# A change to a kernel

A Trainium2 kernel in Tile. Each change is traced through the code before it is run; then its result is given, and at the end why.

## The inputs

From the reference program:

~~~python
kernel_name = 'mk_recurrent_d2_jaxref_r8_99eb28'
~~~

The reference program's inputs, by name, type and shape:

~~~text
L0_attn_x: float32 [1, 2048, 128]
L0_attn_w_qkv: float32 [128, 384]
L0_attn_w_out: float32 [128, 128]
L0_attn_b_out: float32 [128]
L0_attn_gamma: float32 [128]
L0_attn_beta: float32 [128]
L0_ffn_attention_mask: float32 [4, 1, 512, 512]
L0_ffn_position_ids: int32 [4, 512]
L0_ffn_router_w: float32 [128, 1]
L0_ffn_router_b: float32 [1]
L0_ffn_wq: float32 [128, 128]
L0_ffn_wk: float32 [128, 128]
L0_ffn_wv: float32 [128, 128]
L0_ffn_wo: float32 [128, 128]
L0_ffn_w1: float32 [128, 512]
L0_ffn_w2: float32 [512, 128]
L0_ffn_ln1: float32 [128]
L0_ffn_ln2: float32 [128]
L1_attn_W_Q: float32 [16, 128, 64]
L1_attn_W_K: float32 [16, 128, 64]
L1_attn_W_V: float32 [16, 128, 64]
L1_attn_W_O: float32 [16, 64, 128]
L1_attn_b_Q: float32 [16, 64]
L1_attn_b_K: float32 [16, 64]
L1_attn_b_V: float32 [16, 64]
L1_attn_b_O: float32 [128]
L1_ffn_w_gate: int32 [384, 128]
L1_ffn_w_up: int32 [384, 128]
L1_ffn_w_down: int32 [128, 384]
~~~

## The kernel

This version passes the check below. Parts that the changes do not touch are left out, as marked.

~~~python
import math
from contextlib import ExitStack
from fractions import Fraction
import concourse.bass as bass
import concourse.tile as tile
from concourse import mybir
from concourse._compat import with_exitstack
from concourse.masks import make_identity
F32 = mybir.dt.float32
F32R = mybir.dt.float32r
BF16 = mybir.dt.bfloat16
I32 = mybir.dt.int32
U32 = mybir.dt.uint32
AF = mybir.ActivationFunctionType
ALU = mybir.AluOpType
AX = mybir.AxisListType
PSUM = bass.MemoryType.PSUM
DRAM = bass.MemoryType.DRAM
P = 128
S = 2048
D = 128
NC = S // P
NQ = S // 512
H = 16
HD0 = 8
G = 4
KSEL = 256
KC = KSEL - 1
SM = 512
NP = 8
NHB = 3
NS = 6
NEG = -1.0e30
MAGIC = 1.5 * 2.0**23
TWO_PI = 2 * Fraction(
    31415926535897932384626433832795028841971693993751, 10**49
)
def _parts(value, bits, n):
    out = []
    for _ in range(n):
        lsb = Fraction(2) ** (math.frexp(float(value))[1] - bits)
        part = round(value / lsb) * lsb
        out.append(float(part))
        value -= part
    return out
# ... lines 46 to 51 left out
):
    nc = tc.nc
    ctx.enter_context(nc.allow_non_contiguous_dma(reason="small weights and rows of sums"))
    const = ctx.enter_context(tc.tile_pool(name="const", bufs=1))
    small = ctx.enter_context(tc.tile_pool(name="small", bufs=4))
    ident = const.tile([P, P], F32, name="ident")
    make_identity(nc, ident)
    ident_b = const.tile([P, P], BF16, name="ident_b")
    nc.vector.tensor_copy(ident_b, ident)
    def row_load(name, n):
        t = const.tile([P, n], F32, name=f"row_{name}")
        nc.sync.dma_start(out=t, in_=a[name].partition_broadcast(P))
        return t
    def rsqrt(dst, v, n):
        y = small.tile([P, n], F32, tag="rs_y")
        t = small.tile([P, n], F32, tag="rs_t")
        nc.scalar.activation(y, v, AF.Sqrt)
        nc.vector.reciprocal(y, y)
        nc.vector.tensor_tensor(t, y, y, ALU.mult)
        nc.vector.tensor_tensor(t, t, v, ALU.mult)
        nc.vector.tensor_scalar(t, t, -0.5, 1.5, ALU.mult, ALU.add)
        nc.vector.tensor_tensor(dst, y, t, ALU.mult)
    def layernorm(src, dst, n):
        st = small.tile([P, n, 6], F32, tag="ln_st")
        mv = small.tile([P, n, 2], F32, tag="ln_mv")
# ... lines 77 to 79 left out
        v = small.tile([P, n], F32, tag="ln_v")
        r = small.tile([P, n], F32, tag="ln_r")
# ... lines 82 to 87 left out
    xin = const.tile([P, NC, D], F32, name="xin")
    xn1T = const.tile([P, S], F32, name="xn1T")
# ... lines 90 to 94 left out
def transposed(nc, psum, ident, src, dst, tag):
    t = psum.tile([P, 4, P], F32, tag=tag, bufs=NS)
    for i, s in enumerate(src):
        nc.tensor.transpose(t[:, i, :], s, ident)
    n = len(src)
    nc.vector.tensor_copy(dst, t[:, :n, :].rearrange("p a b -> p (a b)"))
@with_exitstack
def layer0(ctx, tc, a, const, small, ident, xin, xn1T, row_load, rsqrt, layernorm):
    nc = tc.nc
    keep = ctx.enter_context(tc.tile_pool(name="l0", bufs=1))
    ps = ctx.enter_context(tc.tile_pool(name="l0_ps", bufs=2, space=PSUM))
    w_qkv = keep.tile([P, 4, G, 3, HD0], F32, name="w_qkv")
# ... lines 107 to 109 left out
    w_k = keep.tile([P, G, 4, 4, HD0], F32, name="w_k")
    w_q = keep.tile([P, G, 4, 4, HD0], F32, name="w_q")
    for i in range(4):
        for t, dst in ((1, w_k), (0, w_q)):
# ... lines 114 to 116 left out
    prow = keep.tile([P, 1], I32, name="prow")
    nc.gpsimd.iota(prow, pattern=[[0, 1]], base=0, channel_multiplier=1)
    lows = []
    for n, bit in (("k", 16), ("q", 8)):
        b = small.tile([P, 1], I32, tag="low_bit")
        nc.vector.tensor_scalar(b, prow, bit, None, ALU.bitwise_and)
        f = keep.tile([P, 1], F32, name=f"low_{n}")
# ... lines 124 to 126 left out
    w_v = keep.tile([P, H, HD0], F32, name="w_v")
    nc.gpsimd.tensor_copy(w_v, w_qkv[:, :, :, 2, :].rearrange("p a b d -> p (a b) d"))
    wo_pad = keep.tile([P, G, D], F32, name="wo_pad")
# ... lines 130 to 136 left out
    router_w = keep.tile([P, 1], F32, name="router_w")
    nc.scalar.dma_start(out=router_w, in_=a["router_w"])
    router_b = row_load("router_b", 1)
    spread = keep.tile([4, P], F32, name="spread")
    nc.gpsimd.memset(spread, 1.0)
    for lo, step in ((0, 1), (31, -1)):
# ... lines 143 to 146 left out
    xne = keep.tile([P, NC, 132], F32, name="xne")
    xnT = keep.tile([P, S], F32, name="xnT")
# ... lines 149 to 154 left out
    g0 = keep.tile([P, NC, D], F32, name="g0")
    rb = ctx.enter_context(tc.tile_pool(name="rb", bufs=1))
    rw = ctx.enter_context(tc.tile_pool(name="rw", bufs=2))
    dram = ctx.enter_context(tc.tile_pool(name="rb_dram", bufs=1, space=DRAM))
    at = ctx.enter_context(tc.tile_pool(name="at", bufs=1))
    aw = ctx.enter_context(tc.tile_pool(name="aw", bufs=2))
# ... lines 161 to 169 left out
):
    nc = tc.nc
    scale = 1.0 / math.sqrt(HD0)
    KB = (P, KC - P)
    def bank(shape):
        return ps.tile(shape, F32, tag="s", bufs=NS, name="t")
    wqkv = rb.tile([P, 3, D], F32, name="r_wqkv")
    for t, n in enumerate(("wq", "wk", "wv")):
        nc.sync.dma_start(out=wqkv[:, t, :], in_=a[n])
    wo = rb.tile([P, D], F32, name="r_wo")
    nc.sync.dma_start(out=wo, in_=a["wo"])
    w1 = rb.tile([P, 512], F32, name="r_w1")
    nc.sync.dma_start(out=w1, in_=a["w1"])
    w2 = rb.tile([P, 4, D], F32, name="r_w2")
# ... lines 184 to 186 left out
    pos = rb.tile([P, NC], I32, name="r_pos")
    nc.sync.dma_start(out=pos, in_=a["pos"])
    tok = rb.tile([P, 512], F32, name="tok")
# ... lines 190 to 193 left out
    before = rb.tile([P, P], F32, name="before")
# ... lines 195 to 199 left out
    last = rb.tile([P, P], F32, name="last")
# ... lines 201 to 210 left out
    rwb = rb.tile([P, P], F32, name="rwb")
    nc.vector.tensor_copy(rwb, router_w.to_broadcast([P, P]))
    wrow = rb.tile([P, S], F32, tag="wrow_qkT", name="wrow")
# ... lines 214 to 219 left out
    wcol = rb.tile([P, NC], F32, name="wcol")
    for i in range(NQ):
        own = rw.tile([P, 4, P], F32, tag="own")
# ... lines 223 to 231 left out
    junk = rb.tile([P, S], BF16, tag="junk_mrows", name="junk")
    cnt = rb.tile([P, 3, NC], F32, name="cnt")
# ... lines 234 to 236 left out
        lo = c * P
# ... lines 238 to 252 left out
    rank = rb.tile([P, NC], F32, name="rank")
    nc.vector.tensor_reduce(rank, cnt.rearrange("p a c -> p c a"), AX.X, ALU.add)
    xs = rb.tile([P, 2, 131], F32, name="xs")
    xs_ps = ps.tile([P, 2, 131], F32, tag="acc1", bufs=1, name="xs_ps")
    nc.vector.memset(xs_ps, 0.0)
    for c in range(NC):
        hot = rw.tile([P, KSEL], F32, tag="hot", bufs=2)
# ... lines 260 to 269 left out
    thr = small.tile([P, 1], F32, tag="thr")
# ... lines 271 to 273 left out
    unsel = rb.tile([P, NC], F32, name="unsel")
    nc.vector.tensor_scalar(unsel, wcol, thr, None, ALU.is_le)
    clamped = small.tile([P, 2], F32, tag="clamped")
    nc.vector.tensor_scalar(clamped, xs[:, :, 129], float(SM - 1), None, ALU.min)
    idx = rb.tile([P, 2], U32, name="idx")
    nc.vector.tensor_copy(idx, clamped)
    mcols = rb.tile([P, 2, SM], F32, tag="mcols_f1", name="mcols")
# ... lines 281 to 285 left out
    mrows = rb.tile([P, 4, KSEL], F32, tag="junk_mrows", name="mrows")
# ... lines 287 to 291 left out
    mdram = dram.tile([SM, KSEL], F32, name="mdram")
    nc.sync.dma_start(out=mdram.rearrange("(i p) k -> p i k", p=P), in_=mrows)
    msel = rb.tile([P, 2, KSEL], F32, name="msel")
# ... lines 295 to 300 left out
    inv = rb.tile([P, 4], F32, name="inv")
    for i in range(4):
        nc.gpsimd.memset(inv[:, i : i + 1], 10000.0 ** (-i / 4.0))
    ang = rb.tile([P, 2, 4], F32, name="ang")
# ... lines 305 to 311 left out
    C = _parts(big, 7, 6)
    T = _parts(TWO_PI, 12, 3)
    def turns(dst, src, period):
        nc.vector.tensor_scalar(dst, src, 1.0 / float(period), MAGIC, ALU.mult, ALU.add)
        nc.vector.tensor_scalar(dst, dst, MAGIC, None, ALU.subtract)
    def take(dst, k, part):
        nc.vector.scalar_tensor_tensor(dst, k, -part, dst, ALU.mult, ALU.add)
    k1 = rb.tile([P, 8], F32, name="k1")
    k2 = rb.tile([P, 2, 8], F32, name="k2")
    two = rb.tile([P, 2, 8], F32, name="two")
# ... lines 322 to 341 left out
    sincos = rb.tile([P, 2, 2, 4], F32, name="sincos")
    nc.scalar.activation(sincos.rearrange("p t b i -> p t (b i)"), two, AF.Sin)
    def rmsnorm(src, gain, dst):
        sq = rw.tile([P, 2, D], F32, tag="sq", bufs=1)
        ss = small.tile([P, 2], F32, tag="ss")
# ... lines 347 to 350 left out
        v = small.tile([P, 2], F32, tag="rms_v")
        rr = small.tile([P, 2], F32, tag="rms_r")
# ... lines 353 to 359 left out
    hn = rb.tile([P, 2, D], F32, tag="hn", name="hn")
    rmsnorm(xs, ln1, hn)
    hnT = rb.tile([P, KSEL], F32, tag="turned", name="hnT")
    transposed(nc, ps, ident, [hn[:, 0, :], hn[:, 1, :]], hnT, "s")
    yield
    v = rb.tile([P, 2, D], F32, name="r_v")
    qkT = rb.tile([P, 2, G, KSEL], F32, tag="wrow_qkT", name="qkT")
    for b in range(2):
# ... lines 368 to 372 left out
        qkv = rw.tile([P, 3 * D], F32, tag="qkv", bufs=1)
        nc.scalar.copy(qkv, t)
        nc.gpsimd.tensor_copy(v[:, b, :], qkv[:, 2 * D :])
        qk = rw.tile([P, 2 * H, 32], F32, tag="qk", bufs=1)
        nc.gpsimd.memset(qk, 0.0)
        heads = qkv[:, : 2 * D].rearrange("p (h d) -> p h d", d=HD0)
        lo, hi = heads[:, :, 0:4], heads[:, :, 4:8]
        sin = sincos[:, 0, b, :].unsqueeze(1).to_broadcast([P, 2 * H, 4])
        cos = sincos[:, 1, b, :].unsqueeze(1).to_broadcast([P, 2 * H, 4])
        u = rw.tile([P, 2 * H, 4], F32, tag="rope")
# ... lines 383 to 385 left out
        u = rw.tile([P, 2 * H, 4], F32, tag="rope")
# ... lines 387 to 389 left out
        for s in range(2):
            t = bank([P, G, P])
            for g in range(G):
                h0 = s * H + 4 * g
                nc.tensor.transpose(
                    t[:, g, :], qk[:, h0 : h0 + 4, :].rearrange("p h d -> p (h d)"), ident
                )
            nc.scalar.copy(qkT[:, s, :, b * P : (b + 1) * P], t)
        yield
    total = rb.tile([P, 2, H], F32, name="total")
    rtot = rb.tile([P, 2, H], F32, name="rtot")
    o = rb.tile([P, 2, D], F32, name="r_o")
    pr, prT = {}, {}
    def head_scores(h):
        g, j = h // 4, h % 4
        rows = slice(32 * j, 32 * j + HD0)
        t = bank([P, 2, KSEL])
        for b in range(2):
            nc.tensor.matmul(
                t[:, b, :], qkT[rows, 0, g, b * P : (b + 1) * P], qkT[rows, 1, g, :],
                start=True, stop=True,
            )
        sc = rw.tile([P, 2, KC], F32, tag="sc")
        nc.vector.scalar_tensor_tensor(
            sc, t[:, :, :KC], scale, msel[:, :, :KC], ALU.mult, ALU.add
        )
        top = small.tile([P, 2], F32, tag="top")
        nc.vector.tensor_reduce(top, sc, AX.X, ALU.max, negate=True)
        p = pr[h] = rw.tile([P, 2, KSEL], F32, tag="pr", name="pr")
        nc.gpsimd.memset(p[:, :, KC:], 0.0)
# ... lines 420 to 424 left out
    def head_turned(h):
        t = bank([P, 2, 2, P])
        for b in range(2):
            for kb in range(2):
                nc.tensor.transpose(t[:, b, kb, :], pr[h][:, b, kb * P : (kb + 1) * P], ident)
        prT[h] = rw.tile([P, 2, 2, P], F32, tag="prT", bufs=3, name="prT")
        nc.vector.tensor_copy(prT[h], t)
    def heads_weighed(hs):
        lo, n = hs[0], len(hs)
        t = bank([P, 2, n, HD0])
        for h in hs:
            for b in range(2):
                for kb in range(2):
                    m = KB[kb]
                    nc.tensor.matmul(
                        t[:, b, h - lo, :],
                        prT[h][:m, b, kb, :],
                        v[:m, kb, h * HD0 : (h + 1) * HD0],
                        start=(kb == 0),
                        stop=(kb == 1),
                    )
        nc.vector.reciprocal(rtot[:, :, lo : lo + n], total[:, :, lo : lo + n])
        nc.vector.tensor_tensor(
            o[:, :, lo * HD0 : (lo + n) * HD0].rearrange("p b (h d) -> p b h d", d=HD0),
            t,
            rtot[:, :, lo : lo + n].unsqueeze(3).to_broadcast([P, 2, n, HD0]),
            ALU.mult,
        )
    for h in range(H + 3):
        if h >= 4 and h % 2 == 0:
            heads_weighed([h - 4, h - 3])
        if 2 <= h < H + 2:
# ... lines 457 to 460 left out
    oT = rb.tile([P, KSEL], F32, tag="turned", name="oT")
    transposed(nc, ps, ident, [o[:, 0, :], o[:, 1, :]], oT, "s")
    yield
    t = bank([P, 2, D])
    for b in range(2):
        nc.tensor.matmul(t[:, b, :], oT[:, b * P : (b + 1) * P], wo, start=True, stop=True)
    y = rb.tile([P, 2, D], F32, name="r_y")
    nc.vector.tensor_tensor(y, t, xs[:, :, 0:D], ALU.add)
    yield
    hn2 = rb.tile([P, 2, D], F32, tag="hn", name="hn2")
    rmsnorm(y, ln2, hn2)
    hn2T = rb.tile([P, KSEL], F32, tag="turned", name="hn2T")
    transposed(nc, ps, ident, [hn2[:, 0, :], hn2[:, 1, :]], hn2T, "s")
    yield
    f1 = rb.tile([P, 4, KSEL], F32, tag="mcols_f1", name="f1")
    for i in range(2):
        t = bank([P, 2, KSEL])
        for f in range(2):
            fb = 2 * i + f
            nc.tensor.matmul(
                t[:, f, :], w1[:, fb * P : (fb + 1) * P], hn2T, start=True, stop=True
            )
        nc.scalar.activation(f1[:, 2 * i : 2 * i + 2, :], t, AF.Gelu_apprx_tanh)
    yield
    t = bank([P, 2, D])
    for b in range(2):
        for fb in range(4):
# ... lines 488 to 490 left out
            )
    nc.vector.tensor_tensor(y, y, t, ALU.add)
    proc = rb.tile([P, 2, D], F32, name="proc")
    for b in range(2):
        nc.vector.tensor_scalar(proc[:, b, :], y[:, b, :], xs[:, b, 128:129], None, ALU.mult)
    yield
    at = small.tile([P, 2, NQ], F32, tag="at")
    for i in range(NQ):
        nc.vector.tensor_scalar(at[:, :, i], xs[:, :, 129], 512.0 * i, None, ALU.subtract)
    for i in range(NQ):
        place = [rw.tile([P, 512], F32, tag="own", name=f"place{b}") for b in range(2)]
        for b in range(2):
            nc.vector.tensor_scalar(place[b], tok, at[:, b, i : i + 1], None, ALU.is_equal)
        t = bank([P, 4, D])
        for c4 in range(4):
            for b in range(2):
                n = KB[b]
                nc.tensor.matmul(
                    t[:, c4, :], place[b][:n, c4 * P : (c4 + 1) * P], proc[:n, b, :],
                    start=(b == 0), stop=(b == 1),
                )
        for c4 in range(4):
            c = 4 * i + c4
            nc.vector.scalar_tensor_tensor(
                g0[:, c, :], xne[:, c, 0:D], unsel[:, c : c + 1], t[:, c4, :],
                ALU.mult, ALU.add,
            )
        gi = g0[:, 4 * i : 4 * i + 4, :]
        nc.scalar.activation(gi, gi, AF.Silu)
        yield
def relu_attention(
    tc, at, aw, small, ps, ident, weights, lows, wo_pad, spread, b_out, gamma, beta,
    xin, xne, xnT, g0, xn1T, layernorm, routed,
):
# ... lines 525 to 528 left out
    def split(dst, t, low):
        high = aw.tile([P, 512], F32R, tag="high")
        nc.scalar.copy(high, t)
        nc.vector.scalar_tensor_tensor(dst, high, low, t, ALU.mult, ALU.add)
    def bank(shape):
        return ps.tile(shape, F32, tag="s", bufs=NS, name="t")
    kT = at.tile([P, G, S], F32R, name="kT")
    va = at.tile([P, NC, H, HD0 + 1], F32, name="va")
    nc.gpsimd.memset(va[:, :, :, HD0 : HD0 + 1], 1.0)
    next(routed)
    for i in range(NQ):
        for g in range(G):
            t = bank([P, 512])
            nc.tensor.matmul(
                t, w_k[:, g, :, :, :].rearrange("p a b d -> p (a b d)"),
                xnT[:, 512 * i : 512 * i + 512], start=True, stop=True,
            )
            split(kT[:, g, 512 * i : 512 * i + 512], t, low_k)
    wv = w_v.rearrange("p h d -> p (h d)")
    for i in range(NQ):
        t = bank([P, 4, P])
        for n in range(4):
            c = 4 * i + n
            nc.tensor.matmul(t[:, n, :], xnT[:, c * P : (c + 1) * P], wv, start=True, stop=True)
        nc.scalar.copy(
            va[:, 4 * i : 4 * i + 4, :, 0:HD0], t.rearrange("p c (h d) -> p c h d", d=HD0)
        )
    last = [None]
    def in_turn(ins):
        if last[0] is not None:
            tc.add_manual_dep(
                ins.ins, last[0].name,
                mybir.DependencyInfo(mybir.DependencyClass.NoSync, mybir.DependencyReason.DATA),
                reason="the order of the steps",
            )
        last[0] = ins.ins
    acc = [ps.tile([P, 512], F32, tag="acc0", bufs=1, name="acc0"), None]
    nc.vector.memset(acc[0], 0.0)
    qTs, on = {}, {}
    def queries(qc):
        for g in range(G):
            t = bank([P, 512])
            w = w_q[:, g, :, :, :].rearrange("p a b d -> p (a b d)")
            nc.tensor.matmul(t, w, xnT[:, 512 * qc : 512 * qc + 512], start=True, stop=True)
            qTs[qc, g] = aw.tile([P, 512], F32R, tag="qT", bufs=5, name=f"qT_{qc}_{g}")
            split(qTs[qc, g], t, low_q)
    def scores(n, busy):
        qc, g, kb = n // 64, n // 16 % 4, n % 16
        r = []
        for j in range(4):
            rows = slice(32 * j, 32 * j + 32)
            t = bank([P, 512])
            in_turn(nc.tensor.matmul(
                t, kT[rows, g, kb * P : (kb + 1) * P], qTs[qc, g][rows, :],
                start=True, stop=True,
            ))
            rt = aw.tile([P, 512], F32, tag="relu", bufs=8, name="rt")
            if (9 * (4 * n + j) % 16 < 9) if busy == 0 else (j + 1) % 4 >= busy - 1:
                nc.scalar.activation(rt, t, AF.Relu, scale=scale)
            else:
                nc.vector.tensor_scalar(rt, t, scale, 0.0, ALU.mult, ALU.max)
            r.append(rt)
        return r
    def products(n, r):
        g, kb = n // 16 % 4, n % 16
        for j in range(4):
            in_turn(nc.tensor.matmul(
                acc[g % 2][32 * j : 32 * j + HD0 + 1, :],
                va[:, kb, 4 * j + g, :],
                r[j],
                start=(kb == 0),
                stop=(kb == NC - 1),
            ))
    def sums_of(qc, g):
        if g == 0:
            on[qc] = aw.tile([P, G, 512], F32, tag="on", bufs=1, name=f"on_{qc}")
        nc.scalar.copy(on[qc][:, g, :], acc[g % 2])
        sums = small.tile([P, 16], F32, tag="sums")
        for j in range(4):
            nc.sync.dma_start(
                out=sums[32 * j : 32 * j + 32, :],
                in_=on[qc][32 * j + HD0 : 32 * j + HD0 + 1, g, :],
            )
        nc.vector.tensor_scalar(sums, sums, 1e-6, None, ALU.add)
        nc.vector.reciprocal(sums, sums)
        rinv = aw.tile([4, 512], F32, tag="rinv", bufs=1, name="rinv")
        nc.sync.dma_start(out=rinv, in_=sums)
        return rinv
    def divided(qc, g, rinv):
        t = bank([P, 512])
        nc.tensor.matmul(t, spread, rinv, start=True, stop=True)
        nc.vector.tensor_tensor(on[qc][:, g, :], on[qc][:, g, :], t, ALU.mult)
    def gated(qc):
        t = bank([P, 4, D])
        for c4 in range(4):
            for g in range(G):
                nc.tensor.matmul(
                    t[:, c4, :], on[qc][:, g, c4 * P : (c4 + 1) * P], wo_pad[:, g, :],
                    start=(g == 0), stop=(g == G - 1),
                )
        cs = slice(4 * qc, 4 * qc + 4)
        y = aw.tile([P, 4, D], F32, tag="y", bufs=1)
        nc.vector.tensor_tensor(y, t, xne[:, cs, 0:D], ALU.add)
        nc.vector.tensor_tensor(y, y, b_out.unsqueeze(1).to_broadcast([P, 4, D]), ALU.add)
        yl = [y[:, c, :] for c in range(4)]
        layernorm(yl, yl, 4)
        nc.vector.tensor_tensor(y, y, gamma.unsqueeze(1).to_broadcast([P, 4, D]), ALU.mult)
        nc.vector.tensor_tensor(y, y, beta.unsqueeze(1).to_broadcast([P, 4, D]), ALU.add)
        nc.vector.tensor_tensor(y, y, g0[:, cs, :], ALU.mult)
        nc.vector.tensor_tensor(xin[:, cs, :], y, xin[:, cs, :], ALU.add)
        layernorm([xin[:, 4 * qc + c, :] for c in range(4)], yl, 4)
        transposed(nc, ps, ident, yl, xn1T[:, 512 * qc : 512 * qc + 512], "s")
    n_steps = NQ * G * NC
    todo = {}
    def plan(n, f, *args):
        todo.setdefault(min(n, n_steps + 1), []).append((f, args))
    queries(0)
    for qc in range(1, NQ):
        plan(64 * qc - 12, queries, qc)
    going = True
    held = None
    for n in range(n_steps + 1):
        if going:
            going = next(routed, "end") != "end"
        if n == 13:
            acc[1] = ps.tile([P, 512], F32, tag="acc1", bufs=1, name="acc1")
            nc.vector.memset(acc[1], 0.0)
        r = scores(n, 0 if not going else 1 if n < 13 else 2) if n < n_steps else None
        if held is not None:
            products(*held)
            m = held[0]
            if m % 16 == 15:
                qc, g = m // 64, m // 16 % 4
                rinv = sums_of(qc, g)
                plan(m + 6, divided, qc, g, rinv)
                if g == G - 1:
                    plan(m + 8, gated, qc)
        held = (n, r)
        for f, args in todo.pop(n, []):
            f(*args)
    for f, args in todo.pop(n_steps + 1, []):
        f(*args)
@with_exitstack
def layer1(ctx, tc, a, const, small, ident, ident_b, x1, xn1T, row_load, out):
    nc = tc.nc
    lw = ctx.enter_context(tc.tile_pool(name="l1", bufs=1))
    ps = ctx.enter_context(tc.tile_pool(name="l1_ps", bufs=2, space=PSUM))
    HID = NHB * P
    W = {}
    for n in ("W_Q", "W_K", "W_V"):
        W[n] = lw.tile([P, NP * P], F32, name=f"w_{n}")
        nc.sync.dma_start(out=W[n], in_=a[n])
    nc.vector.tensor_scalar(W["W_Q"], W["W_Q"], 0.125, None, ALU.mult)
    W_O = lw.tile([P, NP, D], F32, name="w_W_O")
    nc.sync.dma_start(out=W_O, in_=a["W_O"].rearrange("n p m -> p n m"))
    b_q = lw.tile([P, NP], F32, name="b_q")
    nc.sync.dma_start(out=b_q, in_=a["b_Q"])
    nc.vector.tensor_scalar(b_q, b_q, 0.125, None, ALU.mult)
    b_k = lw.tile([P, NP], F32, name="b_k")
    nc.sync.dma_start(out=b_k, in_=a["b_K"])
    b_v = row_load("b_V", NP * P)
    b_o = row_load("b_O", D)
    g1 = lw.tile([P, NC, D], F32, name="g1")
    acc = lw.tile([P, NC, D], F32, name="acc")
    mask_q = lw.tile([P, P], F32, name="mask_q")
# ... lines 694 to 699 left out
    fw = tc.tile_pool(name="l1_f", bufs=1)
    f_pool = fw.__enter__()
    for n, shape in (("w_gate", [P, HID]), ("w_up", [P, HID]), ("w_down", [P, NHB, D])):
        wi = f_pool.tile(shape, I32, tag="wi")
        src = a[n] if n != "w_down" else a[n].rearrange("(b p) m -> p b m", p=P)
        nc.sync.dma_start(out=wi, in_=src)
        ffn[n] = f_pool.tile(shape, F32, name=f"f_{n}")
        nc.vector.tensor_scalar(ffn[n], wi, 1.0 / 127.0, None, ALU.mult)
    for i in range(NQ):
        cols = slice(512 * i, 512 * i + 512)
        hT = f_pool.tile([P, NHB, 512], F32, tag="hT")
        for hb in range(NHB):
            hs = slice(hb * P, (hb + 1) * P)
            t = ps.tile([P, 2, 512], F32, tag="s")
            nc.tensor.matmul(t[:, 0, :], ffn["w_gate"][:, hs], xn1T[:, cols], start=True, stop=True)
            nc.tensor.matmul(t[:, 1, :], ffn["w_up"][:, hs], xn1T[:, cols], start=True, stop=True)
            nc.scalar.activation(hT[:, hb, :], t[:, 0, :], AF.Silu)
            nc.vector.tensor_tensor(hT[:, hb, :], hT[:, hb, :], t[:, 1, :], ALU.mult)
        t = ps.tile([P, 4, D], F32, tag="m", bufs=1)
        for c4 in range(4):
            for hb in range(NHB):
                nc.tensor.matmul(
                    t[:, c4, :], hT[:, hb, c4 * P : (c4 + 1) * P], ffn["w_down"][:, hb, :],
                    start=(hb == 0), stop=(hb == NHB - 1),
                )
        nc.scalar.activation(g1[:, 4 * i : 4 * i + 4, :], t, AF.Silu)
    fw.__exit__(None, None, None)
    wk = ctx.enter_context(tc.tile_pool(name="l1_w", bufs=2))
    K, V, Q, M, Z, ZS, WIDE = {}, {}, {}, {}, {}, {}, {}
    z = ps.tile([P, 2, 2, P], F32, tag="z", bufs=1, name="z")
    def half(e):
        return slice(64 * e, 64 * e + 64)
    def bank():
        return ps.tile([P, 4, P], F32, tag="m", bufs=1, name="m")
    def keys(pr, i):
        ws = slice(pr * P, (pr + 1) * P)
        h, lo = i // 2, 512 * (i % 2)
        if lo == 0:
            for e in range(2):
                K[pr, h, e] = wk.tile([P, 1024], F32R, tag="k", bufs=6, name=f"k_{pr}_{h}_{e}")
        t = bank().rearrange("p a b -> p (a b)")
        nc.tensor.matmul(
            t, W["W_K"][:, ws], xn1T[:, 512 * i : 512 * i + 512], start=True, stop=True
        )
        parts = []
        for e in range(2):
            k = K[pr, h, e][:, lo : lo + 512]
            parts.append((k[half(1 - e), :], t[half(e), :], b_k[half(e), pr : pr + 1], k[half(e), :]))
        return split(parts)
    def split(parts):
        for low, t, b, high in parts:
            nc.scalar.activation(high, t, AF.Identity, bias=b)
        def later():
            for low, t, b, high in parts:
                nc.vector.scalar_tensor_tensor(low, t, b, high, ALU.add, ALU.subtract)
        return later
    def values(pr, i):
        ws = slice(pr * P, (pr + 1) * P)
        h, lo = i // 2, 4 * (i % 2)
        if lo == 0:
            V[pr, h] = wk.tile([P, 8, P], F32, tag="v", bufs=3, name=f"v_{pr}_{h}")
        t = bank()
        for c4 in range(4):
            c = 4 * i + c4
            nc.tensor.matmul(
                t[:, c4, :], xn1T[:, c * P : (c + 1) * P], W["W_V"][:, ws], start=True, stop=True
            )
        def later():
            nc.vector.tensor_tensor(
                V[pr, h][:, lo : lo + 4, :], t,
                b_v[:, ws].unsqueeze(1).to_broadcast([P, 4, P]), ALU.add,
            )
        return later
    def queries(pr, qc):
        ws = slice(pr * P, (pr + 1) * P)
        t = bank().rearrange("p a b -> p (a b)")
        nc.tensor.matmul(
            t, W["W_Q"][:, ws], xn1T[:, 512 * qc : 512 * qc + 512], start=True, stop=True
        )
        parts = []
        for e in range(2):
            q = Q[pr, qc, e] = wk.tile([P, 2, 512], F32R, tag="q", bufs=6, name=f"q_{pr}_{qc}_{e}")
            parts.append((q[half(e), 1, :], t[half(e), :], b_q[half(e), pr : pr + 1], q[half(e), 0, :]))
        low = split(parts)
        def later():
            low()
            for e in range(2):
                q = Q[pr, qc, e]
                nc.sync.dma_start(
                    out=q[half(1 - e), :, :].bitcast(F32), in_=q[half(e), :, :].bitcast(F32)
                )
        return later
    def scores(pr, c, h, e):
        qc, c4 = c // 4, c % 4
        q, k = Q[pr, qc, e], K[pr, h, e]
        n = min(1024, (c + 1) * P - 1024 * h)
        if (pr, qc) not in M:
            M[pr, qc] = wk.tile([P, 2, 4, 2], F32, tag="tops", bufs=3, name=f"tops_{pr}_{qc}")
            Z[pr, qc] = wk.tile([P, 2, 4, 2], F32, tag="sums", bufs=3, name=f"sums_{pr}_{qc}")
        t = ps.tile([P, 1024], F32, tag="s", name="t")
        top = M[pr, qc][:, h, c4, e : e + 1]
        def step(lo, part):
            hi = min(lo + 512, n)
            nc.tensor.matmul(
                t[:, lo:hi], q[:, part, c4 * P : (c4 + 1) * P], k[:, lo:hi],
                start=(part == 0), stop=(part == 1),
            )
        def maximum():
            if h == c // 8:
                nc.vector.tensor_tensor(t[:, n - P : n], t[:, n - P : n], mask_q, ALU.add)
            nc.vector.tensor_reduce(top, t[:, :n], AX.X, ALU.max, negate=True)
        steps = [(step, (lo, part)) for lo in range(0, n, 512) for part in range(2)]
        return steps, maximum, (t, n, top)
    def exponentials(pr, c, h, e, t, n, top):
        p = wk.tile([P, 1024], F32, tag="p", bufs=4, name="p")
        nc.scalar.activation(
            p[:, :n], t[:, :n], AF.Exp, bias=top,
            accum_out=Z[pr, c // 4][:, h, c % 4, e : e + 1],
        )
        return [p[:, lo : lo + P] for lo in range(0, n, P)]
    def turned(pt, ci, ex, kbs, copy):
        n = len(kbs)
        t = ps.tile([P, 4, P], F32, tag="t", name="t")
        def step(i):
            nc.tensor.transpose(t[:, i, :], ex[kbs[i]], ident)
        def evicted():
            copy(pt[:, kbs[0] : kbs[0] + n, ci, :], t[:, :n, :])
        return [(step, (i,)) for i in range(n)], evicted
    def weigh(pr, c0, h, slot, pts):
        n0 = min(8, c0 + 1 - 8 * h)
        n1 = min(8, c0 + 2 - 8 * h)
        def step(kb):
            lo = 0 if kb < n0 else 1
            for e in range(2):
                nc.tensor.matmul(
                    z[half(e), slot, lo:2, :], V[pr, h][:, kb, half(e)], pts[e][:, kb, lo:2, :],
                    start=(kb == 0), stop=(kb >= n0 - 1), skip_group_check=(kb >= n0),
                )
        return [(step, (kb,)) for kb in range(n1)]
    def halves(qc):
        return 1 + qc // 2
    def ratios(pr, qc):
        m = M[pr, qc].rearrange("p h c e -> p h (c e)")
        least = small.tile([P, 1, 8], F32, tag="least", name="least")
        nc.vector.tensor_tensor(least, m[:, 0:1, :], m[:, 1:2, :], ALU.min)
        nc.vector.tensor_tensor(m, least.to_broadcast([P, 2, 8]), m, ALU.subtract)
        nc.scalar.activation(m, m, AF.Exp)
    def shares(pr, qc):
        n = halves(qc)
        m = M[pr, qc].rearrange("p h c e -> p h (c e)")
        s = Z[pr, qc].rearrange("p h c e -> p h (c e)")
        if n == 2:
            nc.vector.tensor_tensor(s, s, m, ALU.mult)
            nc.vector.tensor_tensor(s[:, 0, :], s[:, 0, :], s[:, 1, :], ALU.add)
        nc.vector.reciprocal(s[:, 0, :], s[:, 0, :])
        if n == 2:
            nc.vector.tensor_tensor(m, s[:, 0:1, :].to_broadcast([P, 2, 8]), m, ALU.mult)
            s = m
        for h in range(n):
            w = WIDE[pr, qc, h] = wk.tile([P, 8, 64], F32, tag="wide", name="wide")
            nc.gpsimd.tensor_copy(w, s[:, h, :].unsqueeze(2).to_broadcast([P, 8, 64]))
    def divided(pr, qc, h):
        t = bank()
        w = WIDE[pr, qc, h].rearrange("p (c e) d -> p c (e d)", e=2)
        for c4 in range(4):
            nc.tensor.transpose(t[:, c4, :], w[:, c4, :], ident)
        def later():
            nc.vector.tensor_tensor(ZS[pr, qc, h], ZS[pr, qc, h], t, ALU.mult)
        return later
    def output(pr, qc):
        n = halves(qc)
        t = bank()
        for c4 in range(4):
            for h in range(n):
                nc.tensor.matmul(
                    t[:, c4, :], ZS[pr, qc, h][:, c4, :], W_O[:, pr, :],
                    start=(h == 0), stop=(h == n - 1),
                )
        def later():
            cs = slice(4 * qc, 4 * qc + 4)
            base = b_o.unsqueeze(1).to_broadcast([P, 4, D]) if pr == 0 else acc[:, cs, :]
            nc.vector.tensor_tensor(acc[:, cs, :], t, base, ALU.add)
            if pr == NP - 1:
                res = wk.tile([P, 4, D], F32, tag="res", bufs=1, name="res")
                nc.vector.tensor_tensor(res, acc[:, cs, :], g1[:, cs, :], ALU.mult)
                nc.vector.tensor_tensor(res, res, x1[:, cs, :], ALU.add)
                nc.sync.dma_start(out=out.rearrange("(c p) d -> p c d", p=P)[:, cs, :], in_=res)
        return later
    def four(c0, h):
        return [(c0 + ci, h, e) for e in range(2) for ci in range(2)]
    order = []
    for many, few in (((4, 0), (0, 0)), ((6, 0), (2, 0)), ((8, 0), (8, 1)), ((10, 0), (10, 1))):
        for x in zip(four(*many), four(*few)):
            order += x
    for c0, h in ((12, 0), (14, 0), (12, 1), (14, 1)):
        order += four(c0, h)
    per = len(order)
    rows = [(pr, *x) for pr in range(NP) for x in order]
    ahead = []
    for pr in range(NP):
        first = pr * per
        for row, f, i in (
            (-14, keys, 0), (-11, keys, 1), (-8, values, 0), (-6, values, 1),
            (-10, queries, 0), (-4, queries, 1), (2, keys, 2), (4, keys, 3),
            (6, queries, 2), (8, values, 2), (10, values, 3), (22, queries, 3),
        ):
            ahead.append((first + row, f, (pr, i)))
    ahead.sort(key=lambda x: x[0])
    while ahead[0][0] < 0:
        _, f, args = ahead.pop(0)
        f(*args)()
    pts, slots, left, todo, made = {}, {}, {}, [], {}
    for r, (pr, c, h, e) in enumerate(rows):
        left[pr, c // 2, h] = left.get((pr, c // 2, h), 0) + 1
        left[pr, c // 4] = left.get((pr, c // 4), 0) + 1
    ends = sorted({max(r for r, x in enumerate(rows) if (x[0], x[1] // 2, x[2]) == key)
                   for key in left if len(key) == 3})
    n_slots, after, later = 0, [], None
    def run(steps):
        for f, args in steps:
            f(*args)
    def mixed(a, b):
        return a + b
    r = 0
    with tc.manual_schedule(
        engines={mybir.EngineType.PE, mybir.EngineType.Activation, mybir.EngineType.DVE}
    ):
        while r < len(rows) + 2 or todo or after or later:
            row = rows[r] if r < len(rows) else None
            old = rows[r - 2] if 2 <= r < len(rows) + 2 else None
            s_steps, t_steps, t2_steps = [], [], []
            if row:
                s_steps, maximum, made[r] = scores(*row)
            if old:
                pr, c, h, e = old
                key, ci = (pr, c // 2, h), c % 2
                nb = min(8, c + 1 - 8 * h)
                small_row = min(8, c // 2 * 2 + 2 - 8 * h) <= 4
                if (*key, e) not in pts:
                    pts[(*key, e)] = wk.tile(
                        [P, 4 if small_row else 8, 2, P], F32,
                        tag="pt4" if small_row else "pt8", bufs=4, name="pt",
                    )
                pt = pts[(*key, e)]
                ex = made.pop(r - 2)
                on_act = nb > 4 or r % 4 < 2
                t_steps, evicted = turned(
                    pt, ci, ex, list(range(min(nb, 4))),
                    nc.scalar.copy if on_act else nc.vector.tensor_copy,
                )
            v_steps = []
            if todo:
                share = -(-len(todo) // max(1, due + 1 - r))
                v_steps, todo = todo[:share], todo[share:]
            run(mixed(s_steps, t_steps))
            if row:
                maximum()
            if later:
                later()
                later = None
            if old:
                evicted()
            if row:
                made[r] = exponentials(*row, *made[r])
            if old and nb > 4:
                t2_steps, evicted = turned(pt, ci, ex, list(range(4, nb)), nc.vector.tensor_copy)
            run(mixed(v_steps, t2_steps))
            if t2_steps:
                evicted()
            if old:
                left[key] -= 1
                if not left[key]:
                    due = min((x + 2 for x in ends if x > r), default=r + 4)
                    slot = n_slots % 2
                    n_slots += 1
                    todo += weigh(pr, c // 2 * 2, h, slot, (pts[(*key, 0)], pts[(*key, 1)]))
                    def kept(pr=pr, c0=c // 2 * 2, h=h, slot=slot, r=r):
                        qc = c0 // 4
                        if (pr, qc, h) not in ZS:
                            ZS[pr, qc, h] = wk.tile([P, 4, P], F32, tag="zs", bufs=5, name="zs")
                        lo = c0 % 4
                        nc.scalar.copy(ZS[pr, qc, h][:, lo : lo + 2, :], z[:, slot, :, :])
                        left[pr, qc] -= 4
                        if not left[pr, qc]:
                            if halves(qc) == 2:
                                after.append((ratios, (pr, qc)))
                            after.append((shares, (pr, qc)))
                            for i in range(halves(qc)):
                                after.append((divided, (pr, qc, i)))
                            after.append((output, (pr, qc)))
                    todo.append((kept, ()))
            if after:
                f, args = after.pop(0)
                later = f(*args)
            elif ahead and ahead[0][0] <= r:
                _, f, args = ahead.pop(0)
                later = f(*args)
            r += 1
def kernel(**inputs):
    import numpy as np
    import concourse.bacc as bacc
    from concourse.bass_utils import run_bass_kernel_spmd
    v = {n: np.asarray(x) for n, x in inputs.items()}
    at_most = np.minimum(np.arange(S), SM - 1)
    given = {
        "x": v["L0_attn_x"][0],
        "w_qkv": v["L0_attn_w_qkv"],
        "w_out": v["L0_attn_w_out"],
        "b_out": v["L0_attn_b_out"],
        "gamma": v["L0_attn_gamma"],
        "beta": v["L0_attn_beta"],
        "maskT": v["L0_ffn_attention_mask"][0, 0].T,
        "pos": v["L0_ffn_position_ids"][0][at_most].reshape(NC, P).T,
        "router_w": v["L0_ffn_router_w"],
        "router_b": v["L0_ffn_router_b"],
        "wq": v["L0_ffn_wq"],
        "wk": v["L0_ffn_wk"],
        "wv": v["L0_ffn_wv"],
        "wo": v["L0_ffn_wo"],
        "w1": v["L0_ffn_w1"],
        "w2": v["L0_ffn_w2"],
        "ln1": v["L0_ffn_ln1"],
        "ln2": v["L0_ffn_ln2"],
        "W_Q": v["L1_attn_W_Q"].transpose(1, 0, 2).reshape(D, -1),
        "W_K": v["L1_attn_W_K"].transpose(1, 0, 2).reshape(D, -1),
        "W_V": v["L1_attn_W_V"].transpose(1, 0, 2).reshape(D, -1),
        "W_O": v["L1_attn_W_O"].reshape(NP, P, D),
        "b_Q": v["L1_attn_b_Q"].reshape(NP, P).T,
        "b_K": v["L1_attn_b_K"].reshape(NP, P).T,
        "b_V": v["L1_attn_b_V"].reshape(-1),
        "b_O": v["L1_attn_b_O"],
        "w_gate": v["L1_ffn_w_gate"].T,
        "w_up": v["L1_ffn_w_up"].T,
        "w_down": v["L1_ffn_w_down"].T,
    }
    nc = bacc.Bacc("TRN2", target_bir_lowering=False, num_devices=1)
    arrays, aps = {}, {}
    for name, x in given.items():
        x = np.ascontiguousarray(x)
        arrays[f"in_{name}"] = x
        aps[name] = nc.dram_tensor(
            f"in_{name}", x.shape, mybir.dt.from_np(x.dtype), kind="ExternalInput"
        ).ap()
    out = nc.dram_tensor("out_0", (S, D), F32, kind="ExternalOutput").ap()
    with tile.TileContext(nc) as tc:
        mixed_layers_kernel(tc, aps, out)
    r = run_bass_kernel_spmd(nc, [arrays], core_ids=[0])
    return r.results[0]["out_0"].reshape(1, S, D)
~~~

## The check

Each version is built for the chip and then run in the instruction-level simulator with its race detector on. The run must end, and the outputs must be finite and agree with the reference within bounds. A version can fail by a data race, a semaphore race, a deadlock, NaN or inf, wrong values, a read of memory that it has not written, or a refusal by the build. The simulator fills memory that was never written with NaN and refuses most reads of bytes that still belong to an earlier tile. Tile gives a tile its slot at its first write; tiles of one tag take their slots in the order in which the code first writes them, while other ready work may be reordered; a deadlock over slots is found when the kernel is built.

## Change 1, to the kernel above

~~~diff
--- before.py
+++ after.py
@@ -865,16 +865,15 @@
             nc.tensor.transpose(t[:, c4, :], w[:, c4, :], ident)
         def later():
             nc.vector.tensor_tensor(ZS[pr, qc, h], ZS[pr, qc, h], t, ALU.mult)
+            if h:
+                nc.vector.tensor_tensor(ZS[pr, qc, 0], ZS[pr, qc, 0], ZS[pr, qc, 1], ALU.add)
         return later
     def output(pr, qc):
-        n = halves(qc)
         t = bank()
         for c4 in range(4):
-            for h in range(n):
-                nc.tensor.matmul(
-                    t[:, c4, :], ZS[pr, qc, h][:, c4, :], W_O[:, pr, :],
-                    start=(h == 0), stop=(h == n - 1),
-                )
+            nc.tensor.matmul(
+                t[:, c4, :], ZS[pr, qc, 0][:, c4, :], W_O[:, pr, :], start=True, stop=True
+            )
         def later():
             cs = slice(4 * qc, 4 * qc + 4)
             base = b_o.unsqueeze(1).to_broadcast([P, 4, D]) if pr == 0 else acc[:, cs, :]
@@ -893,107 +892,117 @@
             order += x
     for c0, h in ((12, 0), (14, 0), (12, 1), (14, 1)):
         order += four(c0, h)
-    per = len(order)
-    rows = [(pr, *x) for pr in range(NP) for x in order]
+    per = len(order) // 2
+    turns = [
+        [(pr, *order[i]), (pr, *order[i + 1])] for pr in range(NP) for i in range(0, 2 * per, 2)
+    ]
     ahead = []
     for pr in range(NP):
-        first = pr * per
-        for row, f, i in (
-            (-14, keys, 0), (-11, keys, 1), (-8, values, 0), (-6, values, 1),
-            (-10, queries, 0), (-4, queries, 1), (2, keys, 2), (4, keys, 3),
-            (6, queries, 2), (8, values, 2), (10, values, 3), (22, queries, 3),
+        for turn, f, i in (
+            (-9, queries, 0), (-8, keys, 0), (-7, keys, 1), (-6, queries, 1), (-4, values, 0),
+            (-2, values, 1), (0, keys, 2), (1, keys, 3), (2, queries, 2), (4, values, 2),
+            (6, values, 3), (9, queries, 3),
         ):
-            ahead.append((first + row, f, (pr, i)))
+            ahead.append((pr * per + turn, f, (pr, i)))
     ahead.sort(key=lambda x: x[0])
     while ahead[0][0] < 0:
         _, f, args = ahead.pop(0)
         f(*args)()
-    pts, slots, left, todo, made = {}, {}, {}, [], {}
-    for r, (pr, c, h, e) in enumerate(rows):
-        left[pr, c // 2, h] = left.get((pr, c // 2, h), 0) + 1
-        left[pr, c // 4] = left.get((pr, c // 4), 0) + 1
-    ends = sorted({max(r for r, x in enumerate(rows) if (x[0], x[1] // 2, x[2]) == key)
-                   for key in left if len(key) == 3})
-    n_slots, after, later = 0, [], None
-    def run(steps):
-        for f, args in steps:
-            f(*args)
-    def mixed(a, b):
-        return a + b
-    r = 0
+    left, last = {}, {}
+    for r, rows in enumerate(turns):
+        for pr, c, h, e in rows:
+            for key in ((pr, c // 2, h), (pr, c // 4)):
+                left[key] = left.get(key, 0) + 1
+                last[key] = r
+    ends = sorted({r for key, r in last.items() if len(key) == 3})
+    pts, ex, todo, done, after, later = {}, {}, [], [], [], []
+    n_slots, due, r, waited = 0, 0, 0, 0
+    def blocks(pr, c, h, e):
+        key = (pr, c // 2, h)
+        nb = min(8, c + 1 - 8 * h)
+        few = min(8, c // 2 * 2 + 2 - 8 * h) <= 4
+        if (*key, e) not in pts:
+            pts[(*key, e)] = wk.tile(
+                [P, 4 if few else 8, 2, P], F32, tag="pt4" if few else "pt8", bufs=4, name="pt"
+            )
+        x = ex.pop((pr, c, h, e))
+        return [(pts[(*key, e)], c % 2, x, lo, min(4, nb - lo)) for lo in range(0, nb, 4)]
+    def turned(items, i0):
+        out = []
+        for i, (pt, ci, x, lo, n) in enumerate(items):
+            t = ps.tile([P, 4, P], F32, tag="t", name="t")
+            for k in range(n):
+                nc.tensor.transpose(t[:, k, :], x[lo + k], ident)
+            copy = (nc.scalar.copy, nc.vector.tensor_copy)[(i + i0) % 2]
+            out.append((copy, pt[:, lo : lo + n, ci, :], t[:, :n, :]))
+        return out
+    def evicted(items):
+        for copy, dst, t in items:
+            copy(dst, t)
+    def kept(pr, c0, h, slot):
+        qc = c0 // 4
+        if (pr, qc, h) not in ZS:
+            ZS[pr, qc, h] = wk.tile([P, 4, P], F32, tag="zs", bufs=5, name="zs")
+        nc.scalar.copy(ZS[pr, qc, h][:, c0 % 4 : c0 % 4 + 2, :], z[:, slot, :, :])
+        left[pr, qc] -= 4
+        if not left[pr, qc]:
+            if halves(qc) == 2:
+                after.append((ratios, (pr, qc)))
+            after.append((shares, (pr, qc)))
+            for i in range(halves(qc)):
+                after.append((divided, (pr, qc, i)))
+            after.append((output, (pr, qc)))
     with tc.manual_schedule(
         engines={mybir.EngineType.PE, mybir.EngineType.Activation, mybir.EngineType.DVE}
     ):
-        while r < len(rows) + 2 or todo or after or later:
-            row = rows[r] if r < len(rows) else None
-            old = rows[r - 2] if 2 <= r < len(rows) + 2 else None
-            s_steps, t_steps, t2_steps = [], [], []
-            if row:
-                s_steps, maximum, made[r] = scores(*row)
-            if old:
-                pr, c, h, e = old
-                key, ci = (pr, c // 2, h), c % 2
-                nb = min(8, c + 1 - 8 * h)
-                small_row = min(8, c // 2 * 2 + 2 - 8 * h) <= 4
-                if (*key, e) not in pts:
-                    pts[(*key, e)] = wk.tile(
-                        [P, 4 if small_row else 8, 2, P], F32,
-                        tag="pt4" if small_row else "pt8", bufs=4, name="pt",
-                    )
-                pt = pts[(*key, e)]
-                ex = made.pop(r - 2)
-                on_act = nb > 4 or r % 4 < 2
-                t_steps, evicted = turned(
-                    pt, ci, ex, list(range(min(nb, 4))),
-                    nc.scalar.copy if on_act else nc.vector.tensor_copy,
-                )
-            v_steps = []
+        while r < len(turns) + 1 or todo or done or after or later:
+            rows = turns[r] if r < len(turns) else []
+            old = turns[r - 1] if 1 <= r < len(turns) + 1 else []
+            while done:
+                kept(*done.pop(0))
+            new = []
+            for row in rows:
+                steps, maximum, what = scores(*row)
+                for f, args in steps:
+                    f(*args)
+                maximum()
+                new.append((row, what))
+            for f in later:
+                f()
+            later = []
+            banks = [x for row in old for x in blocks(*row)]
+            cut = (len(banks) + 1) // 2
+            evicted(turned(banks[:cut], 0))
+            for row, what in new:
+                ex[row] = exponentials(*row, *what)
             if todo:
                 share = -(-len(todo) // max(1, due + 1 - r))
-                v_steps, todo = todo[:share], todo[share:]
-            run(mixed(s_steps, t_steps))
-            if row:
-                maximum()
-            if later:
-                later()
-                later = None
-            if old:
-                evicted()
-            if row:
-                made[r] = exponentials(*row, *made[r])
-            if old and nb > 4:
-                t2_steps, evicted = turned(pt, ci, ex, list(range(4, nb)), nc.vector.tensor_copy)
-            run(mixed(v_steps, t2_steps))
-            if t2_steps:
-                evicted()
-            if old:
+                for f, args in todo[:share]:
+                    f(*args)
+                todo = todo[share:]
+            evicted(turned(banks[cut:], cut))
+            for pr, c, h, e in old:
+                key = (pr, c // 2, h)
                 left[key] -= 1
                 if not left[key]:
-                    due = min((x + 2 for x in ends if x > r), default=r + 4)
+                    due = min((x + 1 for x in ends if x > r), default=r + 2)
                     slot = n_slots % 2
                     n_slots += 1
                     todo += weigh(pr, c // 2 * 2, h, slot, (pts[(*key, 0)], pts[(*key, 1)]))
-                    def kept(pr=pr, c0=c // 2 * 2, h=h, slot=slot, r=r):
-                        qc = c0 // 4
-                        if (pr, qc, h) not in ZS:
-                            ZS[pr, qc, h] = wk.tile([P, 4, P], F32, tag="zs", bufs=5, name="zs")
-                        lo = c0 % 4
-                        nc.scalar.copy(ZS[pr, qc, h][:, lo : lo + 2, :], z[:, slot, :, :])
-                        left[pr, qc] -= 4
-                        if not left[pr, qc]:
-                            if halves(qc) == 2:
-                                after.append((ratios, (pr, qc)))
-                            after.append((shares, (pr, qc)))
-                            for i in range(halves(qc)):
-                                after.append((divided, (pr, qc, i)))
-                            after.append((output, (pr, qc)))
-                    todo.append((kept, ()))
-            if after:
+                    todo.append((lambda *x: done.append(x), (pr, c // 2 * 2, h, slot)))
+            f = None
+            if after and after[0][0] in (ratios, shares):
+                g, args = after.pop(0)
+                g(*args)
+            if ahead and ahead[0][0] <= r:
+                _, f, args = ahead.pop(0)
+            elif after and after[0][0] in (divided, output) and waited < r:
                 f, args = after.pop(0)
-                later = f(*args)
-            elif ahead and ahead[0][0] <= r:
-                _, f, args = ahead.pop(0)
-                later = f(*args)
+            if not after or after[0][0] in (ratios, shares):
+                waited = r + 1
+            if f:
+                f = f(*args)
+                later = [f] if f else []
             r += 1
 def kernel(**inputs):
     import numpy as np
~~~

### Trace

1. The diff, hunk by hunk.
- `divided`: its `later` adds `ZS[pr, qc, 1]` into `ZS[pr, qc, 0]` when h is 1 (tag "zs").
- `output`: one matmul per c4, reading only `ZS[pr, qc, 0]`, into the "m" bank.
- `per`, `turns`: 24 turns of two rows per pr instead of 48 rows; new `ahead` offsets.
- `last`, `ends`, `due`: counted in turns.
- `blocks`, `turned`, `evicted`: PSUM tag "t", pools "pt4"/"pt8", "p".
- `kept`: no longer in `todo`; it runs at the start of the next turn from `done` and reads the z bank.
- Main loop: two score rows per turn (tag "s"). `ahead` now takes precedence over `divided`/`output`, and `waited` holds them back. This affects the lifetimes of "tops", "sums", "zs", "q", "k" and "v".

2. `divided`/`output`. The h=1 `later` runs one turn after its transposes, after h=0's `later`; `output` is issued at a turn's end, after that. (A+B)·W equals A·W + B·W, and ZS 0 is already scaled. The operands are SBUF fp32 on DVE. Values hold.

3. Turns within a pr: 0-3 are (4..5,0) with (0..1,0); 4-7 are (6..7) with (2..3); 8-11 are (8..9,0) with h=1; 12-15 are (10..11) likewise; 16-17 (12,0), 18-19 (14,0), 20-21 (12,1), 22-23 (14,1). Ends are 3, 7, 11, 15, 17, 19, 21, 23.

4. PSUM. "s" 2×2 banks, "t" 2, "m" 1, "z" 1: 8 banks, unchanged. Does `turned` ask for three "t" tiles in one call? Two rows give at most 4 blocks and `cut = (len(banks) + 1) // 2` is 2, so each call takes at most 2. The "m" tile of turn r is consumed by `later` in r+1 before the next `bank()`.

5. z slots. Batches hold at most two keys, and `due` empties `todo` in the turn where the next batch is added; `kept` then runs before that batch's first weigh. Batch (6,0),(2,0), added at turn 8, has 8+1+4+1=14 items, run as 4, 4, 3, 3. `kept(6,0)` at turn 12 reads its slot while (2,0) is half accumulated in the same bank. The PSUM page of the Trainium skill says `first_mm` clears bits, not data, so slot (6,0) keeps its values. Tile orders accesses to one bank, so the copy is fenced from the matmuls.

6. "p" has 4 buffers: turn r writes two while r-1's two are still being transposed; r-2's are finished. "pt8": (8,0,e0) is written at turn 9 over (4,0,e0), whose weighs end by turn 8; (12,0,e0) at 17 over (8,0,e0), done by 16; (14,0,e0) at 19 over (10,0,e0), done by 18; the next pr's (6,0,e0) at 29 over (14,1,e0), done by 28. These close.

7. "q", 6 buffers: q3 at turn 9 and the next q0 at 15 replace q0 and q1 (last read turn 7); q1 at 18 replaces q2 (15). "k": h1 at turn 24 replaces the first h0 (19). "v": V[1,1] is created at turn 28 over V[0,0], last weighed by turn 22. All have a prior reader earlier in issue order.

8. Are the `after` functions timely enough for "tops" and "sums", bufs=3? Each M/Z[pr,qc] is first written at relative turn 0 (qc 1, then 0), 8 (qc 2), 16 (qc 3). `ratios` and `shares` read M and Z for qc 2 and 3. For the next pr, turn 24 writes two new ones while qc 3 is still live, so qc 2 must be finished before turn 24.

9. pr 0. `kept(6,0)` at 12 queues qc 1; `kept(2,0)` at 13 queues qc 0. Turn 12: shares 1. 13: divided 1. 14: output 1, `waited`=15. 15: shares 0, `ahead` takes the turn. 16, 17, 18: `ahead`. Batch (10,0),(10,1), added at 16, runs 7+7 items at 17, 18, so qc 2 is queued at 19. 19: divided 0. 20: `ahead`. 21: output 0, `waited`=22. 22: ratios 2, with `ahead`. 23: shares 2. Turn 24 then finds qc 2's tiles released. pr 0 closes with no turn to spare.

10. The leftovers enter pr 1. 24, 25, 26: `ahead`. 27: divided (2,0). 28: `ahead`. 29: qc 3 queued; divided (2,1). 30: `ahead`. 31: output 2. 32: ratios 3. 33: shares 3. 34, 35: divided. 36: output 3, and pr 1's qc 1 was queued at this turn's start; the head is now `shares`, so `waited`=37.

11. pr 1. 37: shares 1 runs; `waited < r` is 37<37, false. 38: divided 1. 39, 40, 41, 42: `ahead` (24+15 to 24+18). 43: output 1, `waited`=44; qc 2 queued behind. 44: shares 0, `ahead`. 45: divided 0. 46: `ahead`. 47: output 0; the head is ratios 2. Only one of `ratios`/`shares` runs per turn, and its check stands before the pop of output, so ratios 2 waits for the end of turn 48 and shares 2 for 49.

12. Turn 48 begins with `scores(2, 4, 0, 0)` and `scores(2, 0, 0, 0)`, whose `maximum()` calls first write M[2,1] and M[2,0]. Live then: M[1,2] (needed by ratios at 48's end), M[1,3] (needed by its own ratios at 56), M[2,1], M[2,0]. That is four tiles in three buffers. Counting M[1,0] and M[1,1] as released does not help.

13. Can the order rescue it? Everything is inside `tc.manual_schedule` for PE, Activation and DVE. The DVE `tensor_reduce` into M[2,0] waits for M[1,2]'s release, while `nc.vector.tensor_tensor(least, ...)` of `ratios(1, 2)`, a reader of M[1,2], stands behind it on the same DVE queue. The wait is circular. "sums" has the same shape: the ACT `exponentials` needs Z[1,2], which shares at 49 still reads.

14. "zs", 5 buffers: pr 1's qc 0 at turn 33 replaces ZS[0,2,1], last used by `later` at 30; its (2,1) at 41 replaces ZS[0,3,1], last used by `later` at 36. These close.

15. Weighing: values, PSUM slots and the other pools hold. The "tops" shortage at turn 48 follows from fixed Python counts on every schedule that keeps the manual order, and would be found while the kernel is built. The forecast is a slot deadlock.

Verdict before the run: it deadlocks (chance of passing: 6 in 100).

### Result

The version deadlocked.

~~~text
DeadlockException: Deadlock detected!
Tile sums_1_2_8652 (needed by I-8678, InstActivation from kernel.py::815) is waiting for a slot of tag 'sums' of pool 'l1_w' (bufs=3); all of that tag's slots are held by sums_0_3_7832, sums_1_0_8301, sums_1_1_8292.
Tile t_8695 (needed by I-8696, InstMatmult from kernel.py::803) is waiting for a slot of tag 's' of pool 'l1_ps' (bufs=2); all of that tag's slots are held by t_8653, t_8659.
If the tiles on a line above must be live at the same time, raise bufs= for their tag or give some of them another tag.
  line 1053, in kernel: with tile.TileContext(nc) as tc:
~~~

## Trying a fix

The first line concerns `sums_1_2`, first written by the `exponentials` of turn 32 (24 + 8), with `bufs=3` held by `sums_0_3`, `sums_1_0` and `sums_1_1`. (14,1) is kept at 29, but the turns that `ahead` takes leave `output` of (0,2) until 31. Then `ratios` of (0,3) runs at 32 and `shares`, the last reader of Z[0,3], at 33, behind the waiting ACT instruction. The "s" line follows: two score tiles await that activation. The new precedence of `ahead` and the `waited` rule set this off. At turn 48 both M and Z need four tiles: (1,2), (1,3), (2,1), (2,0). A fourth buffer for both tags supplies the overlap and keeps the new order; moving `shares` past older `divided` calls would instead press on the two "wide" buffers.

~~~diff
--- before.py
+++ after.py
@@ -795,6 +795,6 @@
         n = min(1024, (c + 1) * P - 1024 * h)
         if (pr, qc) not in M:
-            M[pr, qc] = wk.tile([P, 2, 4, 2], F32, tag="tops", bufs=3, name=f"tops_{pr}_{qc}")
-            Z[pr, qc] = wk.tile([P, 2, 4, 2], F32, tag="sums", bufs=3, name=f"sums_{pr}_{qc}")
+            M[pr, qc] = wk.tile([P, 2, 4, 2], F32, tag="tops", bufs=4, name=f"tops_{pr}_{qc}")
+            Z[pr, qc] = wk.tile([P, 2, 4, 2], F32, tag="sums", bufs=4, name=f"sums_{pr}_{qc}")
         t = ps.tile([P, 1024], F32, tag="s", name="t")
         top = M[pr, qc][:, h, c4, e : e + 1]
~~~

From turn 33 the backlog repeats every 24 turns. Z peaks at four: at 48 with (1,2), (1,3) and two new tiles, and at 56 with (1,3), (2,1), (2,0), (2,2); each earlier tile is released before the new write. M stays within four too. "zs" peaks at four of five, and "wide" follows queue order. The two extra tiles add 128 bytes per partition before padding. The remaining risk is a second shortage or a fault in a left-out part, but the counts make passing likely. Chance of passing: 88 in 100.

The patched version passed the check.

The run confirms that with four buffers per tag the build finds no deadlock and the simulator passes the version; the patched version was not run on a chip. The patch cures the fault and keeps the pairing, the new precedence and `waited`. It gives up 128 bytes per partition before padding. No run tested "tops" alone, so the need for its fourth buffer rests on the count at turn 48. That `shares` moved forward would press on "wide" is likewise untested.

## Why change 1 failed

The deciding rule comes from the code and the message: in a fixed order, every tile of one tag that is live at once needs its own slot, and a release that depends on work queued behind the waiting write cannot free one. Here `shares` of (0,3) reads Z[0,3] on DVE only after `m` is ready. The ACT `Exp` of `ratios` at turn 32 writes `m`, and it stands behind the waiting ACT instruction on the same queue. Before the change `if after:` stood ahead of `elif ahead`, so queued readers did not give way to the `keys`, `queries` and `values` of the next pr, and `bufs=3` sufficed.

On a chip. The build stops while the instructions are being ordered, so no program exists and nothing reaches a chip.

The trace in hindsight. The forecast was right, but the trace located the deadlock at the wrong place. Steps 8 to 10 already held the facts: "32: `ratios` 3. 33: `shares` 3" in substance, and a new qc 2 tile at relative turn 8, which is 32 for pr 1. The "sums" count was not made there.

Step 8: "so qc 2 must be finished before turn 24" is true but omits the tighter demand at turn 32.

Step 9: "pr 0 closes with no turn to spare" holds for turn 24 only. `Z[0,3]`, which is left over from pr 0, is still unread when turn 32 needs its slot.

Step 13: "the ACT `exponentials` needs Z[1,2], which shares at 49 still reads" puts the "sums" block at turn 48. The first shortage comes at turn 32, over `Z[0,3]`.

Step 15: "The "tops" shortage at turn 48" is not what stopped the build. `tops_1_0` and `tops_1_1` are free after their last exponentials by turn 31, so "tops" did not stop turn 32. The count of four at turn 48 stands, but no run reached it with three buffers; the patched version has four for each tag.

To carry over. When a manually ordered loop postpones the last reader of a rotating tile, count the live tiles of each tag separately at every first write, across the border between outer iterations, against `bufs`.
